# A change to a kernel

A Trainium2 kernel in raw Bass. Each change is traced through the code before it is run; then its result is given, and at the end why.

## The inputs

The reference program's inputs, by name, type and shape:

~~~text
x: float32 [4, 512, 512]
fside_BxS2xS2_0: float32 [4, 512, 512]
ctx_1024: float32 [4, 512, 256]
L0_ffn_gate_w: float32 [8, 512]
L0_ffn_w1: float32 [8, 512, 2048]
L0_ffn_b1: float32 [8, 2048]
L0_ffn_w2: float32 [8, 2048, 512]
L0_ffn_b2: float32 [8, 512]
~~~

## The kernel

This version passes the check below.

~~~python
from contextlib import ExitStack
import concourse.bass as bass
from concourse import mybir
ALU = mybir.AluOpType
ACT = mybir.ActivationFunctionType
F32 = mybir.dt.float32
F32R = mybir.dt.float32r
BF16 = mybir.dt.bfloat16
U32 = mybir.dt.uint32
AX = mybir.AxisListType
ds = bass.ds
P = 128
QEPS = 1e-06
QMAX = 127.0
LN_EPS = 1e-05
ROUND = 12582912.0
EULER = 2.718281828459045
def xattn_ffn(
    nc: bass.Bass,
    x: bass.AP,
    gate_up: bass.AP,
    ctx_w: bass.AP,
    gate_w: bass.AP,
    w1: bass.AP,
    b1: bass.AP,
    w2: bass.AP,
    b2: bass.AP,
    out: bass.AP,
):
    B, T, D = x.shape
    O = gate_up.shape[1]
    I = ctx_w.shape[2]
    E, _, DFF = w1.shape
    TOPK = 2
    LANES = 2
    ROUNDS = B // LANES
    BY_ACT, BY_DVE = (), (0, 1)
    WARM = 8
    NORM_ACT, NORM_DVE = (0, 1), ()
    TT = T // P
    KD = D // P
    KI = I // P
    OT = O // P
    NT = B * TT
    FT = 4
    GROUPS = DFF // (FT * P)
    PAIRS = TOPK * GROUPS // 2
    assert O == 2 * I and T == 512 and D == 512 and OT == TT == KD == 4
    x_v = x.rearrange("b (p j) d -> b p j d", j=TT)
    out_v = out.rearrange("b (p j) d -> b p j d", j=TT)
    wt_v = gate_up.rearrange("b (j p) d -> b p j d", p=P)
    cx_v = ctx_w.rearrange("b (j p) i -> b p j i", p=P)
    w1_v = w1.rearrange("e (k p) (u f) -> e u p k f", p=P, f=P)
    w2_v = w2.rearrange("e (u f) d -> e u f d", f=P)
    b1_v = b1.rearrange("e (u f) -> e u f", f=P)
    with ExitStack() as ctx:
        def sb(name, shape, dt=F32, stack=ctx):
            return stack.enter_context(nc.sbuf_tensor(name, shape, dt))
        def sem(name):
            return ctx.enter_context(nc.semaphore(name))
        def lanes(name):
            return [sem(f"{name}{q}") for q in range(LANES)]
        bank = [ctx.enter_context(nc.psum_tensor(f"bank{i}", [P, 512], F32)) for i in range(8)]
        res = sb("res", [P, NT, D])
        xt_hi = sb("xt_hi", [P, KD, B * T], F32R)
        xt_lo = sb("xt_lo", [P, KD, B * T], F32R)
        ident = sb("ident", [P, P])
        ones = sb("ones", [P, P])
        iota8 = sb("iota8", [P, E])
        neg_half = sb("neg_half", [P, 4])
        half = sb("half", [P, 4])
        euler = sb("euler", [P, TOPK * NT])
        gw_rows = sb("gw_rows", [E, D])
        gwt_hi = sb("gwt_hi", [P, KD, E], F32R)
        gwt_lo = sb("gwt_lo", [P, KD, E], F32R)
        logits_t = sb("logits_t", [E, B * T])
        logit_part = sb("logit_part", [E, B])
        logit_sum = sb("logit_sum", [E, 1])
        sum_row = sb("sum_row", [P, E])
        top_v = sb("top_v", [P, 8])
        top_i = sb("top_i", [P, 8], U32)
        top_f = sb("top_f", [P, 8])
        onehot = sb("onehot", [P, TOPK, E])
        picked = sb("picked", [P, NT, E])
        lk = sb("lk", [P, TOPK, NT])
        lmax = sb("lmax", [P, NT])
        lsub = sb("lsub", [P, TOPK, NT])
        lexp = sb("lexp", [P, TOPK, NT])
        lden = sb("lden", [P, NT])
        lrec = sb("lrec", [P, NT])
        rw = sb("rw", [P, PAIRS, NT])
        b1_rows = sb("b1_rows", [TOPK * GROUPS * FT, P])
        b1_col = sb("b1_col", [P, TOPK * GROUPS * FT])
        early = ExitStack()
        def lane_sb(name, shape, dt=F32):
            return [sb(f"{name}{q}", shape, dt, early) for q in range(LANES)]
        wt = lane_sb("wt", [P, OT, D])
        cx = lane_sb("cx", [P, OT, I])
        xn = lane_sb("xn", [P, TT, D])
        xs = lane_sb("xs", [P, TT, D])
        ws = lane_sb("ws", [P, OT, D])
        xq = lane_sb("xq", [P, KD, T], BF16)
        wq = lane_sb("wq", [P, KD, O], BF16)
        av = lane_sb("av", [P, TT, I])
        wsc_row = lane_sb("wsc_row", [P, O])
        amax_x = lane_sb("amax_x", [P, D])
        amax_w = lane_sb("amax_w", [P, D])
        amax_c = lane_sb("amax_c", [P, I])
        stats = lane_sb("stats", [P, TT, 6])
        mv = lane_sb("mv", [P, TT, 2])
        var_e = lane_sb("var_e", [P, TT])
        rstd = lane_sb("rstd", [P, TT])
        nmean = lane_sb("nmean", [P, TT])
        nmr = lane_sb("nmr", [P, TT])
        cmax = lane_sb("cmax", [P, 2, KD])
        cclip = lane_sb("cclip", [P, 2, KD])
        crec = lane_sb("crec", [P, KD])
        ratio = lane_sb("ratio", [P, KD])
        sroot = lane_sb("sroot", [P, KD])
        smooth = lane_sb("smooth", [P, 2, KD])
        rmax = lane_sb("rmax", [P, 2, TT])
        scale = lane_sb("scale", [P, 2, TT])
        rscale = lane_sb("rscale", [P, 2, TT])
        early.close()
        raw1 = sb("raw1", [P, FT, KD, P])
        raw2 = sb("raw2", [P, FT, D])
        w1_hi = [sb(f"w1_hi{h}", [P, FT, KD, P], F32R) for h in range(2)]
        w1_lo = [sb(f"w1_lo{h}", [P, FT, KD, P], F32R) for h in range(2)]
        w2_hi = [sb(f"w2_hi{h}", [P, FT, D], F32R) for h in range(2)]
        w2_lo = [sb(f"w2_lo{h}", [P, FT, D], F32R) for h in range(2)]
        hid = [sb(f"hid{h}", [P, T]) for h in range(2)]
        h_hi = [sb(f"h_hi{h}", [P, T], F32R) for h in range(2)]
        h_lo = [sb(f"h_lo{h}", [P, T], F32R) for h in range(2)]
        b2_row = sb("b2_row", [P, TOPK, D])
        consts_ready = sem("consts_ready")
        own_wait = sem("own_wait")
        x_load = [sem(f"x_load{b}") for b in range(B)]
        wt_load = [sem(f"wt_load{b}") for b in range(B)]
        cx_load = [sem(f"cx_load{b}") for b in range(B)]
        gw_load = sem("gw_load")
        x_in, wt_in, cx_in = lanes("x_in"), lanes("wt_in"), lanes("cx_in")
        srow_ready, wmul_ready = lanes("srow_ready"), lanes("wmul_ready")
        a_ready, res_added = lanes("a_ready"), lanes("res_added")
        dve_link = sem("dve_link")
        pool_link = sem("pool_link")
        gwt_ps, gwt_ready = sem("gwt_ps"), sem("gwt_ready")
        var_ready, rstd_ready, nmr_ready = lanes("var_ready"), lanes("rstd_ready"), lanes("nmr_ready")
        xn_ready, xn2_ready = lanes("xn_ready"), lanes("xn2_ready")
        amaxw_ready, amaxx_ready = lanes("amaxw_ready"), lanes("amaxx_ready")
        amaxc_ready, amaxc_t = lanes("amaxc_ready"), lanes("amaxc_t")
        amaxw_t, amaxx_t = lanes("amaxw_t"), lanes("amaxx_t")
        ratio_ready, root_ready, smooth_ready = lanes("ratio_ready"), lanes("root_ready"), lanes("smooth_ready")
        smooth_rows = lanes("smooth_rows")
        xscale_ready, wscale_ready = lanes("xscale_ready"), lanes("wscale_ready")
        xr_ready, wr_ready = lanes("xr_ready"), lanes("wr_ready")
        xt_ps, wt_ps = lanes("xt_ps"), lanes("wt_ps")
        xq_ready, wq_ready = lanes("xq_ready"), lanes("wq_ready")
        wrow_ps, wrow_ready = lanes("wrow_ps"), lanes("wrow_ready")
        prod_ready = lanes("prod_ready")
        y_down = lanes("y_down")
        gu_ready, silu_ready = lanes("gu_ready"), lanes("silu_ready")
        xn2t_ps, hi_ready, lo_ready = lanes("xn2t_ps"), lanes("hi_ready"), lanes("lo_ready")
        logit_ps, logit_ready = lanes("logit_ps"), lanes("logit_ready")
        sum_ready, sumrow_ps, top_ready = sem("sum_ready"), sem("sumrow_ps"), sem("top_ready")
        logcol_ps, lsub_ready, lexp_ready = sem("logcol_ps"), sem("lsub_ready"), sem("lexp_ready")
        raw1_load = [sem(f"raw1_load{s}") for s in range(FT)]
        raw2_load = [sem(f"raw2_load{s}") for s in range(FT)]
        b1_load, b2_load = sem("b1_load"), sem("b2_load")
        b1_ps, b1_ready = sem("b1_ps"), sem("b1_ready")
        raw_in = sem("raw_in")
        w_hi_ready, w_ready = sem("w_hi_ready"), sem("w_ready")
        up_ready, hid_ready, h_ready = sem("up_ready"), sem("hid_ready"), sem("h_ready")
        y_ready, y_free = sem("y_ready"), sem("y_free")
        stored = sem("stored")
        MULS = 2 * OT
        up_bank, y_bank = bank[0:2], bank[4:8]
        STEPS = FT * B
        block = ctx.enter_context(nc.Block())
        @block.sync
        def _(sp):
            sp.dma_start(gw_rows[:, :], gate_w).then_inc(gw_load, 16)
            for r in range(ROUNDS):
                for q in range(LANES):
                    b = r * LANES + q
                    sp.dma_start(res[:, b * TT:(b + 1) * TT, :], x_v[b]).then_inc(x_load[b], 16)
                for q in range(LANES):
                    b = r * LANES + q
                    if r:
                        sp.wait_ge(wmul_ready[q], MULS * (r - 1) + OT)
                    sp.dma_start(wt[q][:, :, :], wt_v[b]).then_inc(wt_load[b], 16)
                for q in range(LANES):
                    b = r * LANES + q
                    if r:
                        sp.wait_ge(wmul_ready[q], MULS * r)
                    sp.dma_start(cx[q][:, :, :], cx_v[b]).then_inc(cx_load[b], 16)
                for load, ready in ((x_load, x_in), (wt_load, wt_in), (cx_load, cx_in)):
                    for q in range(LANES):
                        sp.wait_ge(load[r * LANES + q], 16)
                        sp.sem_inc(ready[q], 1)
            sp.wait_ge(top_ready, 1)
            def value_of(k):
                return sp.value_load(top_i[0:1, k:k + 1], min_val=0, max_val=E - 1)
            expert = [value_of(0)]
            def load_unit(e, u, s):
                sp.dma_start(raw1[:, s, :, :], w1_v[ds(e, 1), ds(u, 1)].rearrange("e u p k f -> (e u p) k f")
                             ).then_inc(raw1_load[s], 16)
                sp.dma_start(raw2[:, s, :], w2_v[ds(e, 1), ds(u, 1)].rearrange("e u f d -> (e u f) d")
                             ).then_inc(raw2_load[s], 16)
            for s in range(FT):
                load_unit(expert[0], s, s)
                if s == 0:
                    expert.append(value_of(1))
                    for k in range(TOPK):
                        sp.dma_start(b1_rows[k * GROUPS * FT:(k + 1) * GROUPS * FT, :],
                                     b1_v[ds(expert[k], 1)].rearrange("e u f -> (e u) f")).then_inc(b1_load, 16)
            for k in range(TOPK):
                sp.dma_start(b2_row[:, k, :], b2[ds(expert[k], 1), :].to_broadcast([P, D])).then_inc(b2_load, 16)
            for s in range(FT):
                sp.wait_ge(raw1_load[s], 16)
                sp.sem_inc(raw_in, 1)
                sp.wait_ge(raw2_load[s], 16)
                sp.sem_inc(raw_in, 1)
            for g in range(1, TOPK * GROUPS):
                for s in range(FT):
                    sp.wait_ge(w_ready, 2 * ((g - 1) * FT + s) + 2)
                    load_unit(expert[g // GROUPS], (g % GROUPS) * FT + s, s)
                    sp.wait_ge(raw1_load[s], 16 * (g + 1))
                    sp.sem_inc(raw_in, 1)
                    sp.wait_ge(raw2_load[s], 16 * (g + 1))
                    sp.sem_inc(raw_in, 1)
            before = TT + (TOPK * GROUPS - 1) * NT
            for b in range(B - 1):
                sp.wait_ge(y_free, before + (b + 1) * TT)
                sp.dma_start(out_v[b], res[:, b * TT:(b + 1) * TT, :]).then_inc(stored, 16)
            for j in range(TT):
                sp.wait_ge(y_free, before + (B - 1) * TT + j + 1)
                sp.dma_start(out_v[B - 1, :, j, :], res[:, (B - 1) * TT + j, :]).then_inc(stored, 16)
            sp.wait_ge(stored, 16 * (B - 1 + TT))
        @block.gpsimd
        def _(pool):
            g = nc.gpsimd
            g.memset(ident[:, :], 0.0).then_inc(pool_link, 1)
            g.memset(ones[:, :], 1.0)
            g.memset(half[:, :], 0.5)
            g.memset(neg_half[:, :], -0.5)
            g.memset(euler[:, :], EULER)
            g.iota(iota8[:, :], pattern=[[1, E]], base=0, channel_multiplier=0,
                   allow_small_or_imprecise_dtypes=True)
            pool.wait_ge(pool_link, 1)
            g.affine_select(out=ident[:, :], in_=ident[:, :], compare_op=ALU.not_equal, fill=1.0, base=0,
                            pattern=[[-1, P]], channel_multiplier=1).then_inc(consts_ready, 1)
            def root(q, i, c, n):
                pool.wait_ge(ratio_ready[q], 2 * i + c)
                g.tensor_tensor(sroot[q][:, 0:n], ratio[q][:, 0:n], half[:, 0:n], ALU.pow).then_inc(root_ready[q], 1)
            def smooth_weight(q, i, c, src, n):
                pool.wait_ge(srow_ready[q], 2 * i + c)
                for j in range(OT):
                    g.tensor_tensor(ws[q][:, j, 0:n], src[q][:, j, :], wsc_row[q][:, 0:n], ALU.mult
                                    ).then_inc(wmul_ready[q], 1)
            def gate_up_product(q, i):
                for j in range(TT):
                    pool.wait_ge(silu_ready[q], TT * i + j + 1)
                    g.tensor_tensor(av[q][:, j, :], av[q][:, j, :], xn[q][:, j, I:O], ALU.mult
                                    ).then_inc(a_ready[q], 1)
            def add_residual(q, i):
                for j in range(TT):
                    pool.wait_ge(y_down[q], TT * i + j + 1)
                    pool.sem_inc(own_wait, 1)
                    r = res[:, ds((LANES * i + q) * TT + j, 1), :].rearrange("p o d -> p (o d)")
                    g.tensor_tensor(r, r, xs[q][:, j, :], ALU.add).then_inc(res_added[q], 1)
            def round_weight(q, i, c, n):
                pool.wait_ge(wscale_ready[q], 2 * i + c)
                pool.sem_inc(own_wait, 1)
                for j in range(OT):
                    v = ws[q][:, j, 0:n]
                    g.tensor_scalar(v, v, rscale[q][:, 1, j:j + 1], ROUND, ALU.mult, ALU.add
                                    ).then_inc(wr_ready[q], 1)
            def inv_std(q, i, c):
                pool.wait_ge(var_ready[q], 2 * i + c)
                g.tensor_tensor(rstd[q][:, :], var_e[q][:, :], neg_half[:, :], ALU.pow).then_inc(rstd_ready[q], 1)
                pool.wait_ge(rstd_ready[q], 2 * i + c)
                g.tensor_tensor(nmr[q][:, :], nmean[q][:, :], rstd[q][:, :], ALU.mult).then_inc(nmr_ready[q], 1)
            with pool.Fori(0, ROUNDS) as i:
                for q in range(LANES):
                    inv_std(q, i, 1)
                for q in range(LANES):
                    root(q, i, 1, KD)
                for q in range(LANES):
                    smooth_weight(q, i, 1, wt, D)
                for q in range(LANES):
                    round_weight(q, i, 1, D)
                for q in range(LANES):
                    gate_up_product(q, i)
                for q in range(LANES):
                    root(q, i, 2, KI)
                for q in range(LANES):
                    smooth_weight(q, i, 2, cx, I)
                for q in range(LANES):
                    round_weight(q, i, 2, I)
                for q in range(LANES):
                    add_residual(q, i)
                for q in range(LANES):
                    inv_std(q, i, 2)
            pool.wait_ge(lsub_ready, TOPK)
            g.tensor_tensor(lexp[:, :, :].rearrange("p k n -> p (k n)"), euler[:, :],
                            lsub[:, :, :].rearrange("p k n -> p (k n)"), ALU.pow).then_inc(lexp_ready, 1)
        @block.tensor
        def _(pe):
            t = nc.tensor
            def bk(q, k):
                return bank[4 * q + k]
            pe.wait_ge(consts_ready, 1)
            pe.wait_ge(gw_load, 16)
            for k in range(KD):
                last = t.transpose(bank[0][:, k * E:(k + 1) * E], gw_rows[:, k * P:(k + 1) * P], ident[0:E, 0:E])
            last.then_inc(gwt_ps, 1)
            def transpose_wmax(q, i):
                pe.wait_ge(amaxw_ready[q], i + 1)
                if q == 0:
                    pe.wait_ge(gwt_ready, 1)
                for k in range(KD):
                    last = t.transpose(bk(q, 0)[:, k * P:(k + 1) * P], amax_w[q][:, k * P:(k + 1) * P], ident[:, :])
                last.then_inc(amaxw_t[q], 1)
            def transpose_cmax(q, i):
                pe.wait_ge(amaxc_ready[q], i + 1)
                for k in range(KI):
                    last = t.transpose(bk(q, 1)[:, k * P:(k + 1) * P], amax_c[q][:, k * P:(k + 1) * P], ident[:, :])
                last.then_inc(amaxc_t[q], 1)
            def transpose_xmax(q, i, c, n, to):
                pe.wait_ge(amaxx_ready[q], 2 * i + c)
                for k in range(n):
                    last = t.transpose(bk(q, to)[:, k * P:(k + 1) * P], amax_x[q][:, k * P:(k + 1) * P], ident[:, :])
                last.then_inc(amaxx_t[q], 1)
            def spread(dst, col):
                return t.matmul(dst, col.to_broadcast([P, P]), ident[:, :], start=True, stop=True)
            def smooth_to_rows(q, i, c, n, to):
                pe.wait_ge(smooth_ready[q], 2 * i + c)
                for w in range(2):
                    b, o = to[w]
                    for k in range(n):
                        last = spread(bk(q, b)[:, o + k * P:o + (k + 1) * P], smooth[q][:, w, k:k + 1])
                    last.then_inc(smooth_rows[q], 1)
            def transpose_x(q, i, c, n, to):
                base = i * (KD + KI) + (c - 1) * KD
                for k in range(n):
                    for j in range(TT):
                        if k == 0:
                            pe.wait_ge(xr_ready[q], 2 * TT * i + TT * (c - 1) + j + 1)
                        last = t.transpose(bk(q, to[k])[:, j * P:(j + 1) * P], xs[q][:, j, k * P:(k + 1) * P],
                                           ident[:, :])
                    last.then_inc(xt_ps[q], 1)
                return base
            def transpose_w(q, i, c, n, to, free):
                for k in range(n):
                    if free is not None:
                        free(k)
                    for j in range(OT):
                        if k == 0:
                            pe.wait_ge(wr_ready[q], 2 * OT * i + OT * (c - 1) + j + 1)
                        last = t.transpose(bk(q, to[k])[:, j * P:(j + 1) * P], ws[q][:, j, k * P:(k + 1) * P],
                                           ident[:, :])
                    last.then_inc(wt_ps[q], 1)
            def scales_to_row(q, i, c, to):
                pe.wait_ge(wscale_ready[q], 2 * i + c)
                for j in range(OT):
                    last = spread(bk(q, to)[:, j * P:(j + 1) * P], scale[q][:, 1, j:j + 1])
                last.then_inc(wrow_ps[q], 1)
            NQ = KD + KI
            def product(q, i, c, n):
                done = NQ * i + (KD if c == 1 else NQ)
                pe.wait_ge(xq_ready[q], done)
                pe.wait_ge(wq_ready[q], done)
                pe.wait_ge(wrow_ready[q], 2 * i + c)
                for j in range(TT):
                    for k in range(n):
                        last = t.matmul(bk(q, j)[:, 0:O], xq[q][:, k, j * P:(j + 1) * P], wq[q][:, k, :],
                                        start=(k == 0), stop=(k == n - 1))
                    last.then_inc(prod_ready[q], 1)
            def transpose_xn2(q, i):
                for k in range(KD):
                    for j in range(TT):
                        if k == 0:
                            pe.wait_ge(xn2_ready[q], TT * i + j + 1)
                        last = t.transpose(bk(q, k)[:, j * P:(j + 1) * P], xn[q][:, j, k * P:(k + 1) * P],
                                           ident[:, :])
                    last.then_inc(xn2t_ps[q], 1)
            def router(q, i):
                pe.wait_ge(lo_ready[q], KD * i + KD)
                at = (LANES * i + q) * T
                n = 0
                for k in range(KD):
                    for a, v in ((gwt_hi, xt_hi), (gwt_hi, xt_lo), (gwt_lo, xt_hi)):
                        last = t.matmul(bk(q, 3)[0:E, :], a[:, k, :], v[:, k, ds(at, T)],
                                        start=(n == 0), stop=(n == 3 * KD - 1))
                        n += 1
                last.then_inc(logit_ps[q], 1)
            with pe.Fori(0, ROUNDS) as i:
                for q in range(LANES):
                    transpose_wmax(q, i)
                for q in range(LANES):
                    transpose_xmax(q, i, 1, KD, 2)
                for q in range(LANES):
                    smooth_to_rows(q, i, 1, KD, ((2, 0), (3, 0)))
                for q in range(LANES):
                    transpose_x(q, i, 1, KD, (0, 1, 2, 3))
                for q in range(LANES):
                    pe.wait_ge(xq_ready[q], NQ * i + 1)
                    scales_to_row(q, i, 1, 0)
                    def free(k, q=q):
                        if k < KD - 1:
                            pe.wait_ge(xq_ready[q], NQ * i + k + 2)
                        else:
                            pe.wait_ge(wrow_ready[q], 2 * i + 1)
                    transpose_w(q, i, 1, KD, (1, 2, 3, 0), free)
                for q in range(LANES):
                    product(q, i, 1, KD)
                for q in range(LANES):
                    pe.wait_ge(gu_ready[q], TT * i + 2)
                    transpose_cmax(q, i)
                for q in range(LANES):
                    transpose_xmax(q, i, 2, KI, 0)
                for q in range(LANES):
                    smooth_to_rows(q, i, 2, KI, ((1, 0), (0, 0)))
                for q in range(LANES):
                    transpose_x(q, i, 2, KI, (2, 3))
                for q in range(LANES):
                    transpose_w(q, i, 2, KI, (0, 1), None)
                    pe.wait_ge(xq_ready[q], NQ * i + KD + 1)
                    scales_to_row(q, i, 2, 2)
                for q in range(LANES):
                    product(q, i, 2, KI)
                for q in range(LANES):
                    transpose_xn2(q, i)
                for q in range(LANES):
                    router(q, i)
            pe.wait_ge(sum_ready, 1)
            t.matmul(bank[1][:, 0:E], logit_sum[:, 0:1].to_broadcast([E, P]), ident[0:E, 0:E],
                     start=True, stop=True).then_inc(sumrow_ps, 1)
            for n in range(NT):
                last = t.transpose(bank[3][:, n * E:(n + 1) * E], logits_t[:, n * P:(n + 1) * P], ident[0:E, 0:E])
            last.then_inc(logcol_ps, 1)
            for n in range(WARM):
                t.matmul(bank[0][:, :], xt_hi[:, 0, 0:P], xt_hi[:, 0, 0:T], start=True, stop=True)
            pe.wait_ge(b1_load, 16 * TOPK)
            t.transpose(bank[2][:, 0:TOPK * GROUPS * FT], b1_rows[:, :],
                        ident[0:TOPK * GROUPS * FT, 0:TOPK * GROUPS * FT]).then_inc(b1_ps, 1)
            def up(group, h, f, at):
                pe.wait_ge(w_ready, 2 * (group * FT + f) + 1)
                n = 0
                for k in range(KD):
                    for a, v in ((w1_hi, xt_hi), (w1_hi, xt_lo), (w1_lo, xt_hi)):
                        last = t.matmul(up_bank[f % 2][:, :], a[h][:, f, k, :], v[:, k, ds(at, T)],
                                        start=(n == 0), stop=(n == 3 * KD - 1))
                        n += 1
                last.then_inc(up_ready, 1)
            def down(group, h, f, b):
                pe.wait_ge(w_ready, 2 * (group * FT + f) + 2)
                pe.wait_ge(h_ready, group * STEPS + b * FT + f + 1)
                for j in range(TT):
                    if f == 0:
                        pe.wait_ge(y_free, group * NT + b * TT + j + 1)
                    n = 0
                    for a, v in ((h_hi, w2_hi), (h_hi, w2_lo), (h_lo, w2_hi)):
                        last = t.matmul(y_bank[j][:, :], a[f % 2][:, j * P:(j + 1) * P], v[h][:, f, :],
                                        start=(f == 0 and n == 0), stop=(f == FT - 1 and n == 2),
                                        skip_group_check=True)
                        n += 1
                    if f == FT - 1:
                        last.then_inc(y_ready, 1)
            def pair_of_groups(p, final):
                for h in range(2):
                    group = 2 * p + h
                    with pe.Fori(0, B - 1) as b:
                        for f in range(FT):
                            if f < FT - 1:
                                up(group, h, f + 1, b * T)
                            else:
                                up(group, h, 0, b * T + T)
                            down(group, h, f, b)
                    for f in range(FT):
                        if f < FT - 1:
                            up(group, h, f + 1, (B - 1) * T)
                        elif not (final and h):
                            up(group + 1, 1 - h, 0, 0)
                        down(group, h, f, B - 1)
            up(0, 0, 0, 0)
            with pe.Fori(0, PAIRS - 1) as p:
                pair_of_groups(p, False)
            pair_of_groups(PAIRS - 1, True)
        @block.scalar
        def _(act):
            s = nc.scalar
            def bk(q, k):
                return bank[4 * q + k]
            def normalise(q, i, c, ready):
                act.wait_ge(nmr_ready[q], 2 * i + c)
                act.sem_inc(own_wait, 1)
                b = LANES * i + q
                for j in range(TT):
                    s.activation(xn[q][:, j, :], res[:, ds(b * TT + j, 1), :].rearrange("p o d -> p (o d)"),
                                 ACT.Identity, bias=nmr[q][:, j:j + 1], scale=rstd[q][:, j:j + 1]
                                 ).then_inc(ready[q], 1)
            def keep_smooth_row(q, i, c, n, frm):
                act.wait_ge(smooth_rows[q], 4 * i + 2 * c)
                s.copy(wsc_row[q][:, 0:n], bk(q, frm)[:, 0:n]).then_inc(srow_ready[q], 1)
            def round_x(q, i, c, n):
                act.wait_ge(xscale_ready[q], 2 * i + c)
                for j in range(TT):
                    v = xs[q][:, j, 0:n]
                    s.activation(v, v, ACT.Copy, bias=ROUND, scale=rscale[q][:, 0, j:j + 1]
                                 ).then_inc(xr_ready[q], 1)
            NQ = KD + KI
            def integers_x(q, i, c, n, frm):
                for k in range(n):
                    act.wait_ge(xt_ps[q], NQ * i + (c - 1) * KD + k + 1)
                    s.activation(xq[q][:, k, :], bk(q, frm[k])[:, :], ACT.Copy, bias=-ROUND).then_inc(xq_ready[q], 1)
            def integers_w(q, i, c, n, frm):
                for k in range(n):
                    act.wait_ge(wt_ps[q], NQ * i + (c - 1) * KD + k + 1)
                    s.activation(wq[q][:, k, :], bk(q, frm[k])[:, :], ACT.Copy, bias=-ROUND).then_inc(wq_ready[q], 1)
            def keep_scale_row(q, i, c, frm):
                act.wait_ge(wrow_ps[q], 2 * i + c)
                s.copy(wsc_row[q][:, :], bk(q, frm)[:, :]).then_inc(wrow_ready[q], 1)
            with act.Fori(0, ROUNDS) as i:
                for q in range(LANES):
                    normalise(q, i, 1, xn_ready)
                for q in range(LANES):
                    keep_smooth_row(q, i, 1, D, 3)
                for q in range(LANES):
                    round_x(q, i, 1, D)
                for q in range(LANES):
                    integers_x(q, i, 1, KD, (0, 1, 2, 3))
                    keep_scale_row(q, i, 1, 0)
                for q in BY_ACT:
                    integers_w(q, i, 1, KD, (1, 2, 3, 0))
                for q in range(LANES):
                    for j in range(TT):
                        act.wait_ge(gu_ready[q], TT * i + j + 1)
                        s.activation(av[q][:, j, :], xn[q][:, j, 0:I], ACT.Silu).then_inc(silu_ready[q], 1)
                for q in range(LANES):
                    keep_smooth_row(q, i, 2, I, 0)
                for q in range(LANES):
                    round_x(q, i, 2, I)
                for q in range(LANES):
                    integers_x(q, i, 2, KI, (2, 3))
                    keep_scale_row(q, i, 2, 2)
                for q in BY_ACT:
                    integers_w(q, i, 2, KI, (0, 1))
                for q in NORM_ACT:
                    normalise(q, i, 2, xn2_ready)
                for q in range(LANES):
                    at = (LANES * i + q) * T
                    for k in range(KD):
                        act.wait_ge(xn2t_ps[q], KD * i + k + 1)
                        s.copy(xt_hi[:, k, ds(at, T)], bk(q, k)[:, :]).then_inc(hi_ready[q], 1)
                for q in range(LANES):
                    act.wait_ge(logit_ps[q], i + 1)
                    b = LANES * i + q
                    s.activation(logits_t[:, ds(b * T, T)], bk(q, 3)[0:E, :], ACT.Copy,
                                 accum_out=logit_part[:, ds(b, 1)]).then_inc(logit_ready[q], 1)
            def split_hi(n, w1_at, w2_at):
                act.wait_ge(raw1_load[n], 16)
                s.copy(w1_at[1], w1_at[0]).then_inc(w_hi_ready, 1)
                act.wait_ge(raw2_load[n], 16)
                s.copy(w2_at[1], w2_at[0]).then_inc(w_hi_ready, 1)
            for f in range(FT):
                split_hi(f, (raw1[:, f], w1_hi[0][:, f]), (raw2[:, f], w2_hi[0][:, f]))
                if f == 0:
                    act.wait_ge(b1_ps, 1)
                    s.copy(b1_col[:, :], bank[2][:, 0:TOPK * GROUPS * FT]).then_inc(b1_ready, 1)
                    act.wait_ge(b1_ready, 1)
            def pair_of_groups(p, final):
                for h in range(2):
                    group = 2 * p + h
                    with act.Fori(0, B) as b:
                        for f in range(FT):
                            act.wait_ge(up_ready, group * STEPS + b * FT + f + 1)
                            col = group * FT + f
                            bias = b1_col[:, ds(col, 1)]
                            s.activation(hid[f % 2][:, :], up_bank[f % 2][:, :], ACT.Gelu_apprx_tanh,
                                         bias=bias).then_inc(hid_ready, 1)
                            s.activation(h_hi[f % 2][:, :], up_bank[f % 2][:, :], ACT.Gelu_apprx_tanh,
                                         bias=bias).then_inc(hid_ready, 1)
                            nxt = 1 - h
                            if f == 2 and not (final and h):
                                n = (group + 1) * FT + b
                                act.wait_ge(raw_in, 2 * n + 2)
                                s.copy(w1_hi[nxt][:, ds(b, 1)], raw1[:, ds(b, 1)]).then_inc(w_hi_ready, 1)
                                s.copy(w2_hi[nxt][:, ds(b, 1)], raw2[:, ds(b, 1)]).then_inc(w_hi_ready, 1)
            with act.Fori(0, PAIRS - 1) as p:
                pair_of_groups(p, False)
            pair_of_groups(PAIRS - 1, True)
        @block.vector
        def _(dve):
            v = nc.vector
            def bk(q, k):
                return bank[4 * q + k]
            chain = [0, 0]
            def link(ins):
                chain[0] += 1
                ins.then_inc(dve_link, 1)
                dve.wait_ge(dve_link, chain[1] + chain[0])
            dve.wait_ge(gwt_ps, 1)
            g_ps = bank[0][:, 0:KD * E].rearrange("p (k e) -> p k e", e=E)
            link(v.tensor_copy(gwt_hi[:, :, :], g_ps))
            v.tensor_tensor(gwt_lo[:, :, :], g_ps, gwt_hi[:, :, :].bitcast(F32), ALU.subtract).then_inc(gwt_ready, 1)
            def moments(q, i, c):
                b = LANES * i + q
                dve.sem_inc(own_wait, 1)
                for j in range(TT):
                    if c == 2:
                        dve.wait_ge(res_added[q], TT * i + j + 1)
                        dve.sem_inc(own_wait, 1)
                    ins = v.bn_stats(stats[q][:, j, :], res[:, ds(b * TT + j, 1), :].rearrange("p o d -> p (o d)"))
                link(ins)
                dve.sem_inc(own_wait, 1)
                for j in range(TT):
                    ins = v.bn_aggr(mv[q][:, j, :], stats[q][:, j, :])
                link(ins)
                v.tensor_scalar(nmean[q][:, :], mv[q][:, :, 0], -1.0, None, ALU.mult)
                v.tensor_scalar(var_e[q][:, :], mv[q][:, :, 1], LN_EPS, None, ALU.add).then_inc(var_ready[q], 1)
            def abs_max(dst, src, eng_axis=AX.X):
                return v.tensor_reduce(dst, src, eng_axis, ALU.max, apply_absolute_value=True)
            def smoothing(q, i, c, n, act_bank):
                dve.wait_ge(amaxx_t[q], 2 * i + c)
                link(v.tensor_reduce(cmax[q][:, 0, 0:n],
                                     bk(q, act_bank)[:, 0:n * P].rearrange("p (k t) -> p k t", t=P), AX.X, ALU.max))
                link(v.tensor_scalar(cclip[q][:, :, 0:n], cmax[q][:, :, 0:n], QEPS, None, ALU.max))
                link(v.reciprocal(crec[q][:, 0:n], cclip[q][:, 1, 0:n]))
                v.tensor_tensor(ratio[q][:, 0:n], cclip[q][:, 0, 0:n], crec[q][:, 0:n], ALU.mult
                                ).then_inc(ratio_ready[q], 1)
            def inverse(q, i, c, n):
                dve.wait_ge(root_ready[q], 2 * i + c)
                link(v.tensor_scalar(smooth[q][:, 1, 0:n], sroot[q][:, 0:n], QEPS, None, ALU.max))
                v.reciprocal(smooth[q][:, 0, 0:n], smooth[q][:, 1, 0:n]).then_inc(smooth_ready[q], 1)
            def row_scales(q, m, w, n, ready):
                link(abs_max(rmax[q][:, w, :], m[q][:, :, 0:n]))
                link(v.tensor_scalar(scale[q][:, w, :], rmax[q][:, w, :], QEPS, 1.0 / QMAX, ALU.max, ALU.mult))
                v.reciprocal(rscale[q][:, w, :], scale[q][:, w, :]).then_inc(ready[q], 1)
            def smooth_x(q, i, c, n, src, frm):
                dve.wait_ge(smooth_rows[q], 4 * i + 2 * c - 1)
                row = bk(q, frm)[:, 0:n].rearrange("p (o n) -> p o n", o=1).to_broadcast([P, TT, n])
                link(v.tensor_tensor(xs[q][:, :, 0:n], src[q][:, :, :], row, ALU.mult))
                row_scales(q, xs, 0, n, xscale_ready)
            def scale_w(q, i, c, n):
                dve.wait_ge(wmul_ready[q], MULS * i + OT * c)
                row_scales(q, ws, 1, n, wscale_ready)
            def amax_ctx(q, i):
                dve.wait_ge(cx_in[q], i + 1)
                v.tensor_reduce(amax_c[q][:, :], cx[q][:, :, :].rearrange("p j d -> p d j"), AX.X, ALU.max,
                                apply_absolute_value=True).then_inc(amaxc_ready[q], 1)
            NQ = KD + KI
            def integers_w(q, i, c, n, frm):
                for k in range(n):
                    dve.wait_ge(wt_ps[q], NQ * i + (c - 1) * KD + k + 1)
                    v.tensor_scalar(wq[q][:, k, :], bk(q, frm[k])[:, :], -ROUND, None, ALU.add
                                    ).then_inc(wq_ready[q], 1)
            def dequant(q, i, c, dst, ready):
                dve.wait_ge(wrow_ready[q], 2 * i + c)
                for j in range(TT):
                    dve.wait_ge(prod_ready[q], 2 * TT * i + TT * (c - 1) + j + 1)
                    ins = v.scalar_tensor_tensor(out=dst[:, j, :], in0=bk(q, j)[:, :],
                                                 scalar=scale[q][:, 0, j:j + 1], in1=wsc_row[q][:, :],
                                                 op0=ALU.mult, op1=ALU.mult)
                    ins.then_inc(ready, 1)
            with dve.Fori(0, ROUNDS) as i:
                chain[:] = [0, LINKS * i + 1]
                for q in range(LANES):
                    dve.wait_ge(x_in[q], i + 1)
                    moments(q, i, 1)
                for q in range(LANES):
                    dve.wait_ge(wt_in[q], i + 1)
                    v.tensor_reduce(amax_w[q][:, :], wt[q][:, :, :].rearrange("p j d -> p d j"), AX.X, ALU.max,
                                    apply_absolute_value=True).then_inc(amaxw_ready[q], 1)
                for q in range(LANES):
                    dve.wait_ge(xn_ready[q], TT * i + TT)
                    v.tensor_reduce(amax_x[q][:, :], xn[q][:, :, :].rearrange("p j d -> p d j"), AX.X, ALU.max,
                                    apply_absolute_value=True).then_inc(amaxx_ready[q], 1)
                    dve.wait_ge(amaxw_t[q], i + 1)
                    v.tensor_reduce(cmax[q][:, 1, :], bk(q, 0)[:, :].rearrange("p (k t) -> p k t", t=P),
                                    AX.X, ALU.max)
                for q in range(LANES):
                    smoothing(q, i, 1, KD, 2)
                for q in range(LANES):
                    inverse(q, i, 1, KD)
                amax_ctx(0, i)
                for q in range(LANES):
                    smooth_x(q, i, 1, D, xn, 2)
                for q in range(LANES):
                    scale_w(q, i, 1, D)
                amax_ctx(1, i)
                for q in BY_DVE:
                    integers_w(q, i, 1, KD, (1, 2, 3, 0))
                for q in range(LANES):
                    dequant(q, i, 1, xn[q], gu_ready[q])
                for q in range(LANES):
                    dve.wait_ge(amaxc_t[q], i + 1)
                    v.tensor_reduce(cmax[q][:, 1, 0:KI], bk(q, 1)[:, 0:I].rearrange("p (k t) -> p k t", t=P),
                                    AX.X, ALU.max)
                    dve.wait_ge(a_ready[q], TT * i + TT)
                    v.tensor_reduce(amax_x[q][:, 0:I], av[q][:, :, :].rearrange("p j d -> p d j"), AX.X, ALU.max,
                                    apply_absolute_value=True).then_inc(amaxx_ready[q], 1)
                for q in range(LANES):
                    smoothing(q, i, 2, KI, 0)
                for q in range(LANES):
                    inverse(q, i, 2, KI)
                for q in range(LANES):
                    smooth_x(q, i, 2, I, av, 1)
                for q in range(LANES):
                    scale_w(q, i, 2, I)
                for q in BY_DVE:
                    integers_w(q, i, 2, KI, (0, 1))
                for q in range(LANES):
                    dequant(q, i, 2, xs[q], y_down[q])
                for q in range(LANES):
                    moments(q, i, 2)
                for q in NORM_DVE:
                    dve.wait_ge(rstd_ready[q], 2 * i + 2)
                    for j in range(TT):
                        v.tensor_scalar(xn[q][:, j, :], res[:, ds((LANES * i + q) * TT + j, 1), :]
                                        .rearrange("p o d -> p (o d)"), mv[q][:, j, 0:1], rstd[q][:, j:j + 1],
                                        ALU.subtract, ALU.mult).then_inc(xn2_ready[q], 1)
                for q in range(LANES):
                    at = (LANES * i + q) * T
                    for k in range(KD):
                        dve.wait_ge(hi_ready[q], KD * i + k + 1)
                        v.tensor_tensor(xt_lo[:, k, ds(at, T)], bk(q, k)[:, :],
                                        xt_hi[:, k, ds(at, T)].bitcast(F32), ALU.subtract
                                        ).then_inc(lo_ready[q], 1)
                assert chain[0] == LINKS, chain[0]
            chain[:] = [0, LINKS * ROUNDS + 1]
            for q in range(LANES):
                dve.wait_ge(logit_ready[q], ROUNDS)
            v.tensor_reduce(logit_sum[:, :], logit_part[:, :], AX.X, ALU.add).then_inc(sum_ready, 1)
            dve.wait_ge(sumrow_ps, 1)
            link(v.tensor_copy(sum_row[:, :], bank[1][:, 0:E]))
            link(v.max(top_v[:, :], sum_row[:, :]))
            v.max_index(top_i[:, :], top_v[:, :], sum_row[:, :]).then_inc(top_ready, 1)
            dve.wait_ge(top_ready, 1)
            link(v.tensor_copy(top_f[:, :], top_i[:, :]))
            for k in range(TOPK):
                link(v.tensor_scalar(onehot[:, k, :], iota8[:, :], top_f[:, k:k + 1], None, ALU.is_equal))
            dve.wait_ge(logcol_ps, 1)
            cols = bank[3][:, 0:NT * E].rearrange("p (n e) -> p n e", e=E)
            for k in range(TOPK):
                link(v.tensor_tensor(picked[:, :, :], cols,
                                     onehot[:, k:k + 1, :].to_broadcast([P, NT, E]), ALU.mult))
                link(v.tensor_reduce(lk[:, k, :], picked[:, :, :], AX.X, ALU.add))
            link(v.tensor_tensor(lmax[:, :], lk[:, 0, :], lk[:, 1, :], ALU.max))
            for k in range(TOPK):
                v.tensor_tensor(lsub[:, k, :], lk[:, k, :], lmax[:, :], ALU.subtract).then_inc(lsub_ready, 1)
            def split_lo(n, w1_at, w2_at):
                dve.wait_ge(w_hi_ready, 2 * n + 1)
                v.tensor_tensor(w1_at[2], w1_at[0], w1_at[1].bitcast(F32), ALU.subtract).then_inc(w_ready, 1)
                dve.wait_ge(w_hi_ready, 2 * n + 2)
                v.tensor_tensor(w2_at[2], w2_at[0], w2_at[1].bitcast(F32), ALU.subtract).then_inc(w_ready, 1)
            for f in range(FT):
                split_lo(f, (raw1[:, f], w1_hi[0][:, f], w1_lo[0][:, f]), (raw2[:, f], w2_hi[0][:, f], w2_lo[0][:, f]))
            dve.wait_ge(lexp_ready, 1)
            link(v.tensor_tensor(lden[:, :], lexp[:, 0, :], lexp[:, 1, :], ALU.add))
            link(v.reciprocal(lrec[:, :], lden[:, :]))
            for p in range(PAIRS):
                ins = v.tensor_tensor(rw[:, p, :], lexp[:, p * TOPK // PAIRS, :], lrec[:, :], ALU.mult)
            link(ins)
            dve.sem_inc(y_free, TT)
            def pair_of_groups(p, final):
                for h in range(2):
                    group = 2 * p + h
                    last_group = final and h == 1
                    with dve.Fori(0, B) as b:
                        for f in range(FT):
                            step = group * STEPS + b * FT + f
                            dve.wait_ge(hid_ready, 2 * step + 2)
                            v.tensor_tensor(h_lo[f % 2][:, :], hid[f % 2][:, :], h_hi[f % 2][:, :].bitcast(F32),
                                            ALU.subtract).then_inc(h_ready, 1)
                            nxt = 1 - h
                            if f == 2 and not last_group:
                                n = (group + 1) * FT + b
                                dve.wait_ge(w_hi_ready, 2 * n + 2)
                                v.tensor_tensor(w1_lo[nxt][:, ds(b, 1)], raw1[:, ds(b, 1)],
                                                w1_hi[nxt][:, ds(b, 1)].bitcast(F32), ALU.subtract
                                                ).then_inc(w_ready, 1)
                                v.tensor_tensor(w2_lo[nxt][:, ds(b, 1)], raw2[:, ds(b, 1)],
                                                w2_hi[nxt][:, ds(b, 1)].bitcast(F32), ALU.subtract
                                                ).then_inc(w_ready, 1)
                            if last_group and f < TOPK:
                                for j in range(TT):
                                    k = f
                                    r = res[:, ds(b * TT + j, 1), :].rearrange("p o d -> p (o d)")
                                    ins = v.scalar_tensor_tensor(
                                        out=r, in0=b2_row[:, k, :], scalar=rw[:, k * (PAIRS // TOPK), ds(b * TT + j, 1)],
                                        in1=r, op0=ALU.mult, op1=ALU.add)
                                ins.then_inc(dve_link, 1)
                                dve.wait_ge(dve_link, chain[1] + chain[0] + TOPK * b + f + 1)
                        for j in range(TT):
                            dve.wait_ge(y_ready, group * NT + b * TT + j + 1)
                            r = res[:, ds(b * TT + j, 1), :].rearrange("p o d -> p (o d)")
                            ins = v.scalar_tensor_tensor(
                                out=r, in0=y_bank[j][:, :], scalar=rw[:, p, ds(b * TT + j, 1)] if final else
                                rw[:, ds(p, 1), ds(b * TT + j, 1)].rearrange("p a b -> p (a b)"),
                                in1=r, op0=ALU.mult, op1=ALU.add)
                            ins.then_inc(y_free, 1)
            dve.wait_ge(b2_load, 16 * TOPK)
            with dve.Fori(0, PAIRS - 1) as p:
                pair_of_groups(p, False)
            pair_of_groups(PAIRS - 1, True)
LINKS = 44
_INS = ["x", "fside_BxS2xS2_0", "ctx_1024", "L0_ffn_gate_w", "L0_ffn_w1", "L0_ffn_b1", "L0_ffn_w2", "L0_ffn_b2"]
_OUT = (4, 512, 512)
def kernel(**inputs):
    import numpy as np
    import concourse.bacc as bacc
    from concourse.bass_utils import run_bass_kernel_spmd
    nc = bacc.Bacc("TRN2", target_bir_lowering=False, num_devices=1, dynamic_dma_scratch_size=1024)
    arrays, args = {}, []
    for name in _INS:
        a = np.ascontiguousarray(inputs[name])
        arrays[f"in_{name}"] = a
        args.append(nc.dram_tensor(f"in_{name}", a.shape, mybir.dt.from_np(a.dtype), kind="ExternalInput").ap())
    args.append(nc.dram_tensor("out_x", _OUT, F32, kind="ExternalOutput").ap())
    xattn_ffn(nc, *args)
    r = run_bass_kernel_spmd(nc, [arrays], core_ids=[0])
    return r.results[0]["out_x"]
~~~

## The check

Each version is built for the chip and then run in the instruction-level simulator with its race detector on. The run must end, and the outputs must be finite and agree with the reference within bounds. A version can fail by a data race, a semaphore race, a deadlock, NaN or inf, wrong values, a read of memory that it has not written, or a refusal by the build. The simulator fills memory that was never written with NaN and refuses most reads of bytes that still belong to an earlier tile. The race detector takes semaphore waits and drains, with what follows from them, as order. Queue order serves between TensorE's matmuls and transposes, except in the row-tile case below; on another engine it does not order a compute instruction's write after an earlier compute instruction's read, whatever the distance. It also counts as data races, when nothing orders them, two engines on one PSUM bank and 32-partition quadrant, reads included; two matmuls from different row tiles of one tiling mode into one bank and quadrant; and two Pool instructions in which different Q7 cores both read or both write the same 16 partitions, the cores being counted from each operand's start partition. A wait on an engine's compute instruction covers its earlier compute instructions. Most reads of SBUF or PSUM bytes last written under another tensor's name are refused, padding included.

## Change 1, to the kernel above

~~~diff
--- before.py
+++ after.py
@@ -36,7 +36,7 @@
     ROUNDS = B // LANES
     BY_ACT, BY_DVE = (), (0, 1)
     WARM = 8
-    NORM_ACT, NORM_DVE = (0, 1), ()
+    NORM_ACT, NORM_DVE = (), (0, 1)
     TT = T // P
     KD = D // P
     KI = I // P
~~~

### Trace

1. The one hunk turns `NORM_ACT, NORM_DVE = (0, 1), ()` into `(), (0, 1)`. ACT loses `normalise(q, i, 2, xn2_ready)` for both lanes. DVE gains, after `moments(q, i, 2)`, a wait on `rstd_ready[q]` and four `tensor_scalar` per lane. These read `res`, `mv[q]` and `rstd[q]`, write `xn[q]` and increment `xn2_ready[q]`. No PSUM bank or size changes. ROUNDS = 4 // 2 = 2.

2. Operands and values: is the new instruction legal and equal? `mv[q][:, j, 0:1]` and `rstd[q][:, j:j + 1]` are both fp32 [P,1] scalars, and the Vector page of the Trainium skill asks two such scalars to share a dtype. `(res - mean) * rstd` equals `res * rstd + nmr`. The step closes.

3. Inputs of the new reads. `mv` is written by `bn_aggr`, followed by `link(ins)`, a completed wait. `res` was updated by Pool, and `moments` waited `res_added[q] >= TT * i + j + 1`. `rstd_ready[q]` rises by one per `inv_std`: round 0 needs 2, round 1 needs 4, exactly the second call's increment. A later increment needs a later `var_ready`, so no overshoot matters.

4. Writes of `xn[q]`. The earlier readers are Silu on ACT and `gate_up_product` on Pool. Pool waits `silu_ready`, then increments `a_ready`; DVE waited `a_ready[q] >= TT * i + TT`. Those reads and DVE's own earlier dequant writes are ordered. PE waits `xn2_ready` 1..4 in round 0 and 5..8 in round 1, and DVE supplies four per round. ACT's next `normalise(q, i, 1, ...)` follows its waits on `xn2t_ps`. Closed.

5. Could DVE in round 1 overwrite `mv` while the new instruction still reads it? DVE waits `hi_ready[q]`; ACT raised it after `xn2t_ps`, which PE raised after all four `xn2_ready`. That chain returns to DVE, so `mv` is ordered. PE's writes to the banks that `dequant` read follow `xn2_ready`, a later DVE completion. Closed. No cycle appears: Pool supplies `rstd_ready` without needing the normalised result.

6. The removed block also removed `act.wait_ge(nmr_ready[q], 2 * i + 2)`. Pool still executes in `inv_std(q, i, 2)`: `g.tensor_tensor(nmr[q][:, :], nmean[q][:, :], rstd[q][:, :], ALU.mult).then_inc(nmr_ready[q], 1)`. It reads `nmean[q]`, which DVE rewrites in the next round's `moments`. What orders that rewrite after this read? The old chain was `nmr_ready` to ACT, `xn2_ready` to PE, `xn2t_ps` to ACT, `hi_ready` to DVE. The new chain starts at `rstd_ready`, the instruction before the nmr multiply.

7. Lane 0, round 0: Pool's order is rstd[0], nmr[0], rstd[1], nmr[1]. DVE waits `rstd_ready[1] >= 2`; a wait on a Pool compute instruction covers its earlier compute instructions, hence nmr[0]. The lane 0 rewrite of `nmean[0]` is ordered.

8. Lane 1, round 0: nmr[1] is Pool's last instruction of the round. DVE proceeds on `rstd_ready[1] >= 2`, normalises, waits `hi_ready`, writes `xt_lo`, and enters round 1. There `moments(0, 1, 1)` waits `x_in[0]` and links, and `moments(1, 1, 1)` waits `x_in[1] >= 2` and links, then writes `nmean[1]` with `v.tensor_scalar(nmean[q][:, :], mv[q][:, :, 0], -1.0, ...)`.

9. Can one of those waits cover nmr[1] indirectly? `x_in` comes from SP, whose latest Pool wait there is `wmul_ready[q] >= MULS * r` = 8, met in the second `smooth_weight`, before `inv_std(q, 0, 2)`. `dve_link` is DVE's own. `hi_ready` depends on ACT and PE, and neither waits on Pool after nmr[1] by then: ACT's next `nmr_ready` wait is round 1, and DVE sees its result only at `xn_ready`, after the `nmean[1]` rewrite. Pool's round 1 root instructions come later still. `Fori` is entered per engine, and no printed line puts a barrier there. The read on Pool and the write on DVE of `nmean[1]` therefore stand unordered.

10. Remaining places. `rstd[1]` is rewritten by Pool in round 1 after the wait on `rstd_ready[0] >= 3`, whose instruction follows nmr[1], so that is ordered; the same wait covers the nmr[1] rewrite. `nmr_ready[1] >= 3` in round 1 still needs all three Pool increments. After round 1, nmr[1] lies past about 110 KiB of the early region, while the later buffers fill about 96 KiB, so no overlap follows.

11. The certain fault is the lost ordering between Pool's nmr[1] read of `nmean[1]` and DVE's round 1 rewrite. In time the read almost surely finishes first, so values should stay right, but a detector counting only waits should report it. The forecast is a data race.

Verdict before the run: it fails with a data race (chance of passing: 6 in 100).

### Result

The version failed with a data race.

~~~text
RaceCondition: Single-core race (core 0)
WRITE(nmean1) without proper synchronization with prior op READ(nmean1) which is Pool instruction #72, but this WRITE is only synchronized with Pool instructions through #71.
Prior Instruction I-819 :  PL TensorTensor wait:S[rstd_ready1]>=R[Pool_tmp_696] out=[dt.float32@nmr1_set:[[4, 128], [1, 4]]] in=[dt.float32@nmean1_set:[[4, 128], [1, 4]], dt.float32@rstd1_set:[[4, 128], [1, 4]]] op=AluOpType.mult  update:S[nmr_ready1]++1
Current Instruction I-3382 : DVE TensorScalarPtr wait:S[dve_link]>=R[DVE_tmp_3379] out=[dt.float32@nmean1_set:[[4, 128], [1, 4]]] in=[dt.float32@mv1_set:[[8, 128], [2, 4]], -1] op0=AluOpType.mult reverse0=False op1=AluOpType.bypass reverse1=False apply_transpose=False is_tensor_scalar_addr=False is_scalar_tensor_tensor=False is_tensor_tensor_scan=False negate_second_output=False 
~~~

## Trying a fix

Step 9 found this: Pool #72 is I-819, the nmr[1] multiply reading nmean1, and DVE's I-3382 rewrites nmean1 ordered only through #71, the rstd[1] instruction. DVE's new wait must name nmr_ready, whose increment completes the missing read; NORM_DVE stays (0, 1).

~~~diff
--- before.py
+++ after.py
@@ -716,5 +716,5 @@
                     moments(q, i, 2)
                 for q in NORM_DVE:
-                    dve.wait_ge(rstd_ready[q], 2 * i + 2)
+                    dve.wait_ge(nmr_ready[q], 2 * i + 2)
                     for j in range(TT):
                         v.tensor_scalar(xn[q][:, j, :], res[:, ds((LANES * i + q) * TT + j, 1), :]
~~~

Each inv_std adds one to nmr_ready[q], so counts 2 and 4 name the second call of each round. The multiply itself follows a wait on rstd_ready, so rstd is covered too. Pool needs nothing from the normalisation to reach it, so no cycle appears, and the next increment needs a later var_ready. No space changes. The remaining risk is a different unordered pair that the first message hid. Chance of passing: 93 in 100.

The patched version passed the check.

The run confirms that waiting on `nmr_ready[q]` restores the lost order and that no second race was hidden; it does not reach a chip, where the patched version was not run. The patch cures the fault for the check with real ordering and keeps the move to DVE whole. It gives up only the overlap of DVE's normalise with Pool's `nmr` multiply.

## Why change 1 failed

The deciding rule comes from the check: only waits and drains, with what follows from them, order Pool's read before DVE's later write, and a wait on an engine's compute instruction covers its earlier compute instructions but none after it. Before the change, ACT's wait on `nmr_ready[q]` at 2i+2 protected these lines. The overview page of the Trainium skill calls unsynchronised access a real hazard, but here the second-pass `nmr` is dead: round 1 rewrites it before `normalise` reads it.

On a chip. Only the checker objects to this; by the code and the pages no harm to the result on a chip follows (not run).

The trace in hindsight. The forecast of a data race was right. Steps 6 to 9 decided it, and they hold. The recounts of step 10 hold too: the large early buffers total 110 KiB and the later ones 96 KiB. Step 9 leans on unprinted builder behaviour for `Fori`; the message settles that no barrier ordered the pair. Step 11's "almost surely finishes first" is a timing guess; the firmer ground for right values is that the second-pass `nmr` has no reader. The patched version passed, so the lost wait was the only fault the check had to report.

To carry over. When work moves to another engine and its wait changes from the last to an earlier increment of a producer's sequence, check each later instruction of that sequence: whatever it reads must not be rewritten, and whatever it writes must not be read or rewritten, by another engine, or by the producer itself if that is not TensorE or the row-tile case applies, and in PSUM no other engine may touch its bank and 32-partition quadrant, reads included, unless some other wait or a drain, or what follows from them, orders the pair. Take the last lane separately, since no later lane's wait covers it.
